# A change to a kernel

A Trainium2 kernel in raw Bass. Each change is traced through the code before it is run; then its result is given, and at the end why.

## The inputs

From the reference program:

~~~python
kernel_name = 'mk_conv_preact_d1_conv_nchw128_r4_14a504'
_drawn_inputs = setup_inputs
def setup_inputs(seed: int=0):
    np.random.seed(seed)
    _w = jnp.asarray
    def _rec_inputs():
        import jax
        import jax.numpy as jnp
        _gk = jax.random.key(seed)
        x = -0.0003957 + 1 * jax.random.normal(jax.random.fold_in(_gk, 1), (32, 32, 56, 56), jnp.float32)
        return x
    x = _rec_inputs()
    def _L0_conv_setup():
        import jax, jax.numpy as jnp
        import numpy as np
        DILATED_KS = (7, 7)
        SCALING = 1.0
        GROUPS = 1
        STRIDE = (1, 1)
        PADDING = (3, 3)
        def construct_kernel(weight, P):
            Hk, Wk = DILATED_KS
            lim_h, lim_w = (Hk // 2, Wk // 2)
            O, Cg, K = weight.shape
            ph = jnp.clip(P[0] * SCALING, -lim_h, lim_h) + lim_h
            pw = jnp.clip(P[1] * SCALING, -lim_w, lim_w) + lim_w
            ih = jnp.floor(ph).astype(jnp.int32)
            iw = jnp.floor(pw).astype(jnp.int32)
            rh = ph - ih
            rw = pw - iw
            cidx = jnp.broadcast_to(jnp.arange(Cg)[:, None], (Cg, K))
            kern = jnp.zeros((O, Cg, Hk, Wk), dtype=weight.dtype)
            corners = [(0, 0, (1 - rh) * (1 - rw)), (0, 1, (1 - rh) * rw), (1, 0, rh * (1 - rw)), (1, 1, rh * rw)]
            for di, dj, frac in corners:
                kern = kern.at[:, cidx, ih + di, iw + dj].add(weight * frac[None], mode='drop')
            return kern
        key = jax.random.key(seed)
        k1, k2, k3, k4 = jax.random.split(key, 4)
        x = jax.random.normal(k1, (32, 32, 56, 56), dtype=jnp.float32)
        weight = jax.random.normal(k2, (32, 32, 9), dtype=jnp.float32) * 0.05
        P = jax.random.normal(k3, (2, 32, 9), dtype=jnp.float32)
        bias = jax.random.normal(k4, (32,), dtype=jnp.float32) * 0.05
        return {'x': x, 'weight': weight, 'P': P, 'bias': bias}
    _L0_conv_all = _L0_conv_setup()
    _L0_conv_in = {k: v for k, v in _L0_conv_all.items() if k in ('weight', 'P', 'bias')}
    del _L0_conv_all
    return {'x': x, 'L0_conv_weight': _L0_conv_in['weight'], 'L0_conv_P': _L0_conv_in['P'], 'L0_conv_bias': _L0_conv_in['bias']}
def setup_inputs(seed=0):
    import zlib
    import numpy as np
    out = dict(_drawn_inputs(seed))
    spreads = {}
    factors = {}
    for name, (base, spread) in spreads.items():
        noise = np.random.default_rng([zlib.crc32(name.encode()), seed]).standard_normal(out[name].shape)
        drawn = base * np.exp(spread * noise) if base else spread * noise
        out[name] = jnp.asarray(drawn.astype(out[name].dtype))
    for name, factor in factors.items():
        out[name] = (out[name] * factor).astype(out[name].dtype)
    return out
~~~

## The kernel

This version passes the check below. Parts that the changes do not touch are left out, as marked.

~~~python
import concourse.bass as bass
from concourse import mybir
from contextlib import ExitStack
BATCH, CH, SIDE = 32, 32, 56
TAPS = 7
POINTS = 9
GROUPS = 4
ROWS = SIDE // GROUPS
PER = 2
UNITS = BATCH // PER
PLANE = ROWS * SIDE
PAD = TAPS // 2
WPAD = 64
QW = SIDE // 4
QS = QW + 1
N = PER * ROWS * QW
SLOTS = ROWS + 1
XLINES = PER * SLOTS
HALF = 64
# ... lines 20 to 22 left out
RING = 4
WINDOW = (2, 1, 0, 3)
STREAMS = [(1, 1), (1, 0), (1, 2), (0, 1), (0, 0), (0, 2), (2, 1), (2, 0), (2, 2)]
NS = len(STREAMS)
BATCHES = [(0, 1), (1, 2), (3, 1), (4, 2), (6, 1), (7, 2)]
THIRDS = 3
DIFFS = 4
NORMS = 2
OUTS = 7
NEWTON = 6
# ... lines 33 to 38 stand in the diff
    fp32 = mybir.dt.float32
    fp16 = mybir.dt.float16
    i32 = mybir.dt.int32
    ALU = mybir.AluOpType
    ACT = mybir.ActivationFunctionType
    AX = mybir.AxisListType
    ctx = ExitStack()
    with ctx:
        def sb(name, shape, dt):
            return ctx.enter_context(nc.sbuf_tensor(name, shape, dt))
        def ps(name, shape):
            return ctx.enter_context(nc.psum_tensor(name, shape, fp32))
        def sem(name):
            return ctx.enter_context(nc.semaphore(name))
        xraw = sb("xraw", [128, RING * PER, PLANE], fp32)
        junk = sb("junk", [128, 2, PER, PLANE], fp16)
        moments = sb("moments", [128, 2 * PER], fp32)
        ssq = moments[:, 0:PER]
        xsum = moments[:, PER:2 * PER]
        negmean = sb("negmean", [128, PER], fp32)
# ... lines 59 to 62 left out
        scale = sb("scale", [128, PER], fp32)
        offset = sb("offset", [128, PER], fp32)
        xn = sb("xn", [128, 2, 2, XLINES, WPAD // 2], fp32)
        d = sb("d", [128, 2, XLINES, WPAD // 2], fp32)
        e = sb("e", [128, 3, 2, XLINES, QS], fp32)
        xs = sb("xs", [128, 2, NS, 2, SLOTS, QS, PER], fp16)
        xb = sb("xb", [128, 2, NS, 2, SLOTS, QS, PER], fp16)
        m11 = sb("m11", [128, N], fp32)
        eo = sb("eo", [128, N, 2], fp32)
        part = sb("part", [128, 2, N, 2], fp32)
        result = sb("result", [128, 2, PER * PLANE], fp32)
        wnat = sb("wnat", [CH, CH * POINTS], fp32)
        pts = sb("pts", [CP, 2, CHUNKS], fp32)
# ... lines 76 to 82 stand in the diff
        cols = sb("cols", [CP, CHUNKS, 8, CH], fp32)
        kern = sb("kern", [128, 4, 2, 2, HALF], fp32)
        sums4 = sb("sums4", [128, 5, 2, 2, HALF], fp32)
        w = sb("w", [128, 2, NS, 2, 2, HALF], fp16)
        wmax = sb("wmax", [CH, 1], fp32)
        srow = sb("srow", [1, 5], fp32)
        scales = sb("scales", [128, 3], fp32)
        biascol = sb("biascol", [128, 1], fp32)
        ones = sb("ones", [1, 128], fp32)
        unused = sb("unused", [1, 1], fp32)
        zeros = sb("zeros", [128, 512], fp16)
        ps_eo = ps("ps_eo", [128, 2, 512])
        ps_x = ps("ps_x", [128, 2, 512])
        ps_y = ps("ps_y", [128, 2, 512])
        ps_s = ps("ps_s", [128, 512])
        ps_stat = ps("ps_stat", [128, 512])
        var_ps = ps_stat[:, 0:PER]
        mean_ps = ps_stat[:, PER:2 * PER]
        x_loaded = [sem(f"x_loaded_{r}") for r in range(RING)]
        stored = [sem("stored_even"), sem("stored_odd")]
        weights_loaded = sem("weights_loaded")
# ... lines 104 to 109 stand in the diff
        folded = sem("folded")
        var_ready = sem("var_ready")
        std_ready = sem("std_ready")
        newton = sem("newton")
        normalised = sem("normalised")
        last_group_normalised = sem("last_group_normalised")
        differenced = sem("differenced")
        hi_ready = sem("hi_ready")
        lo_ready = sem("lo_ready")
        conv_done = sem("conv_done")
# ... lines 120 to 126 stand in the diff
        ones_built = sem("ones_built")
        ident_built = sem("ident_built")
        zeros_built = sem("zeros_built")
        xn_zeroed = sem("xn_zeroed")
        ends_zeroed = sem("ends_zeroed")
        edges_zeroed = sem("edges_zeroed")
        hats = sem("hats")
        diag_ready = sem("diag_ready")
        cols_ready = sem("cols_ready")
        weights_turned = sem("weights_turned")
        wmax_ready = sem("wmax_ready")
        wmax_row = sem("wmax_row")
        srow_step = sem("srow_step")
        scales_in_psum = sem("scales_in_psum")
        scales_ready = sem("scales_ready")
        kern_in_psum = sem("kern_in_psum")
        kern_ready = sem("kern_ready")
        filt_summed = sem("filt_summed")
        whi_ready = sem("whi_ready")
        wlo_ready = sem("wlo_ready")
        marked = sem("marked")
        block = ctx.enter_context(nc.Block())
        def image(r, m):
            return xraw[:, r * PER + m, :]
# ... lines 151 to 169 stand in the diff
            return QS - 1 if STREAMS[s] in ((1, 1), (1, 2), (2, 1), (2, 2)) else QS
        def stream(s, par, count):
            i, j = STREAMS[s]
            if j != 1:
                return e[:, i].rearrange("p s (m n) q -> p s m (n q)", m=PER)
            src = xn[:, par, 0] if i == 1 else d[:, i // 2]
            return src[:, :, 1:2 * width(s):2].rearrange("p (m n) q -> p m n q", m=PER)
        def halves(par, n, s, count):
# ... lines 178 to 207 left out
        def _(sp):
            def load(u, r, groups=range(GROUPS)):
                for m in range(PER):
                    for g in groups:
                        fetch(sp, u, r, m, g)
            def store(u, par):
                sp.wait_ge(combined, OUTS * u + OUTS)
# ... lines 215 to 225 stand in the diff
                    u = it * RING + h
                    sp.wait_ge(seeded, 2 * u + 2)
                    sp.wait_ge(last_group_normalised, NORMS * u + NORMS)
                    load(u + RING, h)
                    store(u, h % 2)
            for u in range(UNITS - RING, UNITS - 1):
                store(u, u % 2)
            last_store(sp, 0)
            for par in range(2):
# ... lines 235 to 257 stand in the diff
            def root(u):
                act.wait_ge(var_ready, u + 1)
                act.activation(std[:, :], var[:, :], ACT.Sqrt).then_inc(std_ready, 1)
            def normalise(u, r, first=False):
                act.wait_ge(newton, NEWTON * (u + 1))
                if not first:
                    act.wait_ge(differenced, DIFFS * (u - 1))
                    act.wait_ge(hi_ready, NS * (u - 1))
                    act.wait_ge(lo_ready, NS * (u - 1))
# ... lines 267 to 271 left out
            def high(u, par, s, count, first=False):
                if s == 0:
                    act.wait_ge(normalised, NORMS * (u + 1))
                    act.wait_ge(last_group_normalised, NORMS * (u + 1))
                else:
                    act.wait_ge(differenced, DIFFS * u + {1: 1, 3: 2, 4: 3, 6: 2, 7: 4}[s])
                if not first:
                    act.wait_ge(conv_done, NS * (u - 2) + s + count)
                act.activation(halves(par, 0, s, count), stream(s, par, count), ACT.Copy).then_inc(hi_ready, count)
            def middle(u, first=False):
                act.wait_ge(conv_done, NS * u + 1)
                if not first:
                    act.wait_ge(combined, OUTS * (u - 1) + 1)
                act.activation(m11[:, :], bank(0), ACT.Identity, bias=biascol[:, 0:1],
                               scale=scales[:, 1:2]).then_inc(m11_ready, 1)
            def seed(u, r, k, first=False):
                if first:
                    act.wait_ge(marked, k + 1)
                else:
                    act.wait_ge(combined, OUTS * (u - 1) + (4, 7)[k])
# ... lines 292 to 344 stand in the diff
            for h in range(RING):
                u = UNITS - RING + h
                step(u, h, (u + 3) // RING, u + 1 < UNITS, u + 2 < UNITS, u + 3 < UNITS)
            last_store(act, 1)
        @block.vector
        def _(dve):
            def mean(u):
# ... lines 352 to 357 stand in the diff
            def rstd(u, first=False):
                dve.wait_ge(std_ready, u + 1)
                k = NEWTON * u
                dve.reciprocal(rinv[:, :], std[:, :]).then_inc(newton, 1)
                dve.wait_ge(newton, k + 1)
                dve.tensor_tensor(rtmp[:, :], rinv[:, :], rinv[:, :], ALU.mult).then_inc(newton, 1)
                dve.wait_ge(newton, k + 2)
                dve.tensor_tensor(rtmp[:, :], rtmp[:, :], var[:, :], ALU.mult).then_inc(newton, 1)
                dve.wait_ge(newton, k + 3)
# ... lines 367 to 377 left out
            def odd_differences(u, par):
                dve.wait_ge(normalised, NORMS * (u + 1))
                dve.wait_ge(last_group_normalised, NORMS * (u + 1))
                less(e[:, 1], xn[:, par, 0, :, 0:2 * QS:2], 2, xn[:, par, 0, :, 1:2 * QS:2])
            def differences(u, par):
                half = 2 * QS + 1
                dve.wait_ge(normalised, NORMS * (u + 1))
                dve.wait_ge(last_group_normalised, NORMS * (u + 1))
                even = xn[:, par, 1, :, 0:half]
                before = bass.AP(tensor=even.tensor, offset=even.offset - 1, ap=even.ap)
                less(d[:, :, :, 0:half], before, 1, xn[:, par, 0, :, 0:half])
            def second_differences(u, i):
                dve.wait_ge(differenced, DIFFS * u + 2)
                less(e[:, i], d[:, i // 2, :, 0:2 * QS:2], 2, d[:, i // 2, :, 1:2 * QS:2])
            def low(u, par, s, count):
                dve.wait_ge(hi_ready, NS * u + s + count)
                dve.tensor_tensor(halves(par, 1, s, count), stream(s, par, count), halves(par, 0, s, count),
                                  ALU.subtract).then_inc(lo_ready, count)
# ... lines 396 to 399 left out
            def outs_0(u):
                dve.wait_ge(conv_done, NS * u + 3)
                dve.wait_ge(m11_ready, u + 1)
                add(eo[:, :, :], pair_of(ps_eo), twice(m11[:, :]))
            def outs_1(u):
                dve.wait_ge(conv_done, NS * u + 4)
                dve.wait_ge(combined, OUTS * u + 1)
                add(part[:, 0], twice(bank(3)), eo[:, :, :])
            def outs_2(u, par, nth):
                dve.wait_ge(conv_done, NS * u + 6)
                dve.wait_ge(combined, OUTS * u + 2)
                dve.wait_ge(stored[par], LOAD * nth)
                for m in range(PER):
                    add(two_phases(result[:, par, PLANE * m:PLANE * (m + 1)], 0), pair_of(ps_x)[:, m::PER],
                        part[:, 0, m::PER])
            def outs_3(u):
                dve.wait_ge(conv_done, NS * u + 7)
                dve.wait_ge(combined, OUTS * u + 1)
                add(part[:, 1], twice(bank(6)), eo[:, :, :])
            def outs_4(u, par):
                dve.wait_ge(conv_done, NS * u + 9)
                dve.wait_ge(combined, OUTS * u + 5)
                for m in range(PER):
                    add(two_phases(result[:, par, PLANE * m:PLANE * (m + 1)], 1), pair_of(ps_y)[:, m::PER],
                        part[:, 1, m::PER])
            def step(u, h, nth, nxt, stats, early):
# ... lines 426 to 451 left out
                outs_4(u, h)
            dve.memset(zeros[:, :], 0.0).then_inc(zeros_built, 1)
            for n in range(16):
                g, r, t = n % 4, n // 4 % 2, n // 8
                dve.memset(offs[:, n:n + 1], -float(4 * t + WINDOW[g] - 1 + r)).then_inc(offs_built, 1)
            dve.memset(ones[:, :], 1.0).then_inc(ones_built, 1)
            dve.memset(xn[:, :, :, :, 0:1], 0.0).then_inc(xn_zeroed, 1)
            dve.memset(xn[:, :, :, :, 1 + SIDE // 2:WPAD // 2], 0.0).then_inc(xn_zeroed, 1)
# ... lines 460 to 466 stand in the diff
            for a, b, t in ((0, 16, 0), (16, 24, 1)):
                dve.scalar_tensor_tensor(hat[:, :, a:b], pts[:, t, :].unsqueeze(2).broadcast_to([CP, CHUNKS, b - a]),
                                         float(PAD), offs[:, a:b].unsqueeze(1).broadcast_to([CP, CHUNKS, b - a]),
                                         ALU.add, ALU.add).then_inc(hats, 1)
            dve.wait_ge(hats, 3)
            dve.scalar_tensor_tensor(hat[:, :, :], hat[:, :, :], -1.0, hat[:, :, :], ALU.mult, ALU.min
# ... lines 473 to 494 stand in the diff
            dve.tensor_scalar(srow[:, 0:1].bitcast(i32), srow[:, 1:2].bitcast(i32), 0x7F800000, None,
                              ALU.bitwise_and).then_inc(srow_step, 1)
            dve.wait_ge(srow_step, 3)
            dve.reciprocal(srow[:, 1:2], srow[:, 0:1]).then_inc(srow_step, 1)
            dve.wait_ge(srow_step, 4)
            dve.tensor_scalar(srow[:, 2:3], srow[:, 1:2], W_SCALE, None, ALU.mult).then_inc(srow_step, 1)
            dve.tensor_scalar(srow[:, 3:4], srow[:, 0:1], 1.0 / (W_SCALE * X_SCALE), None,
                              ALU.mult).then_inc(srow_step, 1)
# ... lines 503 to 516 stand in the diff
                dve.wait_ge(whi_ready, n + 1)
                src, dst = filters(n)
                dve.tensor_tensor(flat(w[:, 1, dst]), flat(src), flat(w[:, 0, dst]), ALU.subtract
# ... lines 520 to 548 stand in the diff
            for h in range(4):
                u = UNITS - 4 + h
# ... lines 551 to 560 stand in the diff
                               base=0, pattern=[[-1, CH]], channel_multiplier=1).then_inc(ident_built, 1)
            for n in range(8):
                j, q = n // 2, n % 2
                pool.memset(offs[:, 16 + n:17 + n], -float(4 * q + j)).then_inc(offs_built, 1)
            pool.memset(own[:, :], 0.0).then_inc(own_built, 1)
            for n in range(CHUNKS):
# ... lines 567 to 625 stand in the diff
            for k in range(CHUNKS):
# ... lines 627 to 676 stand in the diff
                pe.wait_ge(lo_ready, NS * u + s + 1)
# ... lines 678 to 699 stand in the diff
                    if s == 4:
                        if stats:
                            both_moments(u + 2, early)
                        pe.wait_ge(seeded, 2 * u + 1)
                    if s == 6:
                        pe.wait_ge(combined, OUTS * u + 2)
# ... lines 706 to 713 stand in the diff
            for h in range(4):
                u = UNITS - 4 + h
                step(u, u % 2, u // 2, u + 2 < UNITS, u + 3 < UNITS)
# ... lines 717 to 730 left out
~~~

## The check

Each version is built for the chip and then run in the instruction-level simulator with its race detector on. The run must end, and the outputs must be finite and agree with the reference within bounds. A version can fail by a data race, a semaphore race, a deadlock, NaN or inf, wrong values, a read of memory that it has not written, or a refusal by the build. The simulator fills memory that was never written with NaN and refuses most reads of bytes that still belong to an earlier tile. The race detector takes semaphore waits and drains, with what follows from them, as order. Queue order serves between TensorE's matmuls and transposes, except in the row-tile case below; on another engine it does not order a compute instruction's write after an earlier compute instruction's read, whatever the distance. It also counts as data races, when nothing orders them, two engines on one PSUM bank and 32-partition quadrant, reads included; two matmuls from different row tiles of one tiling mode into one bank and quadrant; and two Pool instructions in which different Q7 cores both read or both write the same 16 partitions, the cores being counted from each operand's start partition. A wait on an engine's compute instruction covers its earlier compute instructions. Most reads of SBUF or PSUM bytes last written under another tensor's name are refused, padding included.

## Change 1, to the kernel above

~~~diff
--- before.py
+++ after.py
@@ -33,6 +33,7 @@
 DMA = 16
 LOAD = PER * GROUPS * DMA
 SHIFTS = GROUPS * DMA
+PIECES = [(0, 1), (1, 2), (3, 1), (4, 2)]
 CHUNKS = 3
 CP = CH * CHUNKS
 def build(nc, x, weight, P, bias, out):
@@ -76,7 +77,6 @@
         offs = sb("offs", [CP, 24], fp32)
         hat = sb("hat", [CP, CHUNKS, 24], fp32)
         ident = sb("ident", [CH, CH], fp32)
-        eye = sb("eye", [128, 128], fp32)
         fold = sb("fold", [128, 128], fp32)
         own = sb("own", [CP, CH], fp32)
         diag = sb("diag", [CP, CHUNKS, 16, CH], fp32)
@@ -104,6 +104,13 @@
         points_loaded = sem("points_loaded")
         bias_loaded = sem("bias_loaded")
         shifted = [[sem(f"shifted_{'even' if par == 0 else 'odd'}_{b}") for b in range(THIRDS)] for par in range(2)]
+        image_loaded = sem("image_loaded")
+        image_summed = sem("image_summed")
+        image_folded = sem("image_folded")
+        image_mean = sem("image_mean")
+        third_loaded = sem("third_loaded")
+        piece_shifted = [sem(f"piece_shifted_{n}") for n in range(len(PIECES))]
+        piece_shifted_too = [sem(f"piece_shifted_too_{n}") for n in range(len(PIECES))]
         sum_ready = sem("sum_ready")
         negmean_ready = sem("negmean_ready")
         ssq_ready = sem("ssq_ready")
@@ -120,7 +127,6 @@
         m11_ready = sem("m11_ready")
         seeded = sem("seeded")
         combined = sem("combined")
-        eye_built = sem("eye_built")
         own_built = sem("own_built")
         fold_built = sem("fold_built")
         offs_built = sem("offs_built")
@@ -151,19 +157,36 @@
         def dram_rows(t, u, m, g):
             return t[bass.ds(u * PER + m, 1), :, GROUPS - 1 - g::GROUPS, :].rearrange("m c n w -> (m c) n w")
         def fetch(queue, u, r, m, g):
+            first, third = (isinstance(u, int) and (u, m) == (0, 0)), isinstance(u, int) and u == 2
             queue.dma_start(image(r, m)[32 * g:32 * g + 32, :].rearrange("c (n w) -> c n w", w=SIDE),
-                            dram_rows(x, u, m, g)).then_inc(x_loaded[r], DMA)
+                            dram_rows(x, u, m, g)).then_inc(
+                                image_loaded if first else third_loaded if third else x_loaded[r], DMA)
+        def loaded(r, nth):
+            return LOAD * (nth + 1) - {0: LOAD // PER, 2: LOAD}.get(r, 0)
         def mean_fold(u):
-            return (1, 3)[u] if isinstance(u, int) and u < 2 else u + 2
+            return (1, 3, 5)[u] if isinstance(u, int) and u < 3 else u + 3
         def var_fold(u):
-            return 2 if isinstance(u, int) and u == 0 else u + 3
+            return (2, 4)[u] if isinstance(u, int) and u < 2 else u + 4
+        def last_group(u, m):
+            return (xn[96:128, u % 2, :, SLOTS * m:SLOTS * m + ROWS, 1:1 + SIDE // 2],
+                    image(u % RING, m)[96:128, :].rearrange("p (n w k) -> p k n w", n=ROWS, k=2))
+        def shift(queue, par, s, count, groups, done):
+            line = QS * PER
+            run = count * 2 * SLOTS * line
+            src = xs[:, par, s:s + count].rearrange("p s a n q m -> p (s a n q m)")
+            dst = xb[:, par, s:s + count].rearrange("p s a n q m -> p (s a n q m)")
+            for g in groups:
+                past, k = divmod(WINDOW[g] + 2, GROUPS)
+                f = WINDOW.index(k)
+                queue.dma_start(dst[32 * g:32 * g + 32, 0:run - line * past],
+                                src[32 * f:32 * f + 32, line * past:run]).then_inc(done, DMA)
         def put(queue, u, par, m, g):
             queue.dma_start(dram_rows(out, u, m, g),
                             result[32 * g:32 * g + 32, par, PLANE * m:PLANE * (m + 1)].rearrange(
                                 "c (n w) -> c n w", w=SIDE)).then_inc(stored[par], DMA)
         def last_store(queue, first):
-            queue.wait_ge(combined, OUTS * UNITS)
             for m in range(PER):
+                queue.wait_ge(combined, OUTS * UNITS - PER + 1 + m)
                 for g in (first, first + 2):
                     put(queue, UNITS - 1, (UNITS - 1) % 2, m, g)
         def width(s):
@@ -215,11 +238,21 @@
                 for m in range(PER):
                     for g in range(GROUPS):
                         put(sp, u, par, m, g)
-            load(0, 0, (0, 1))
+            sp.dma_start(pts[:, :, :], P.rearrange("t c (a k) -> (c a) t k", a=CHUNKS)).then_inc(points_loaded, DMA)
+            sp.dma_start(wnat[:, :], weight.rearrange("o c k -> o (c k)")).then_inc(weights_loaded, DMA)
+            fetch(sp, 0, 0, 0, 0)
+            fetch(sp, 0, 0, 0, 1)
+            fetch(sp, 0, 0, 1, 0)
+            sp.wait_ge(image_loaded, LOAD // PER)
+            sp.wait_ge(x_loaded[0], loaded(0, 0))
             load(1, 1)
             sp.dma_start(biascol[:, :], bias.rearrange("(a c b) -> a c b", a=1, b=1)
                          .broadcast_to([GROUPS, CH, 1])).then_inc(bias_loaded, DMA)
-            load(2, 2)
+            sp.wait_ge(ends_zeroed, THIRDS + 1)
+            for n, (s, count) in enumerate(PIECES):
+                sp.wait_ge(hi_ready, s + count)
+                sp.wait_ge(lo_ready, s + count)
+                shift(sp, 0, s, count, (0, 2), piece_shifted[n])
             load(3, 3)
             with sp.Fori(0, UNITS // RING - 1) as it:
                 for h in range(RING):
@@ -235,23 +268,35 @@
                 sp.wait_ge(stored[par], LOAD * (UNITS // 2))
         @block.scalar
         def _(act):
-            for m in range(PER):
-                for g in (2, 3):
-                    fetch(act, 0, 0, m, g)
+            fetch(act, 0, 0, 0, 2)
+            fetch(act, 0, 0, 0, 3)
+            for g in (1, 2, 3):
+                fetch(act, 0, 0, 1, g)
             act.wait_ge(ones_built, 1)
             act.activation(unused[:, :], ones[:, 0:1], ACT.Sqrt)
             def sums(u, r, nth):
-                act.wait_ge(x_loaded[r], LOAD * (nth + 1))
-                if not isinstance(u, int) or u > 0:
-                    act.wait_ge(folded, mean_fold(u - 1))
+                if isinstance(u, int) and u == 2:
+                    act.wait_ge(third_loaded, LOAD)
+                else:
+                    act.wait_ge(x_loaded[r], loaded(r, nth))
+                act.wait_ge(folded, mean_fold(u - 1))
                 for m in range(PER):
                     last = act.activation(junk[:, r % 2, m, :], image(r, m), ACT.Identity, accum_out=xsum[:, m:m + 1])
                 last.then_inc(sum_ready, 1)
+            def first_sums():
+                act.wait_ge(image_loaded, LOAD // PER)
+                act.activation(junk[:, 0, 0, :], image(0, 0), ACT.Identity, accum_out=xsum[:, 0:1]
+                               ).then_inc(image_summed, 1)
+                act.wait_ge(x_loaded[0], loaded(0, 0))
+                act.activation(junk[:, 0, 1, :], image(0, 1), ACT.Identity, accum_out=xsum[:, 1:2]
+                               ).then_inc(sum_ready, 1)
             def squares(u, r):
-                act.wait_ge(negmean_ready, u + 1)
                 if not isinstance(u, int) or u > 0:
+                    act.wait_ge(negmean_ready, u + 1)
                     act.wait_ge(folded, var_fold(u - 1))
                 for m in range(PER):
+                    if isinstance(u, int) and u == 0:
+                        act.wait_ge((image_mean, negmean_ready)[m], 1)
                     last = act.activation(junk[:, r % 2, m, :], image(r, m), ACT.Square, bias=negmean[:, m:m + 1],
                                           accum_out=ssq[:, m:m + 1])
                 last.then_inc(ssq_ready, 1)
@@ -292,53 +337,71 @@
                 photo = xraw[:, PER * r:PER * (r + 1), :].rearrange("p m (n k) -> p m n k", k=4)[:, :, :, k::2]
                 act.activation(pair_of((ps_x, ps_y)[k]).rearrange("p (n m) k -> p m n k", m=PER), photo,
                                ACT.Copy, scale=scales[:, 2:3]).then_inc(seeded, 1)
-            def step(u, h, nth, nxt, stats, early, first=False, second=False):
+            def step(u, h, nth, nxt, stats, early):
                 a = 1 - h % 2
                 if nxt:
-                    high(u + 1, a, *BATCHES[0], first=first)
+                    high(u + 1, a, *BATCHES[0])
                 if stats:
                     squares(u + 2, (h + 2) % RING)
                 if nxt:
-                    high(u + 1, a, *BATCHES[1], first=first)
-                middle(u, first)
-                seed(u, h, 0, first)
+                    high(u + 1, a, *BATCHES[1])
+                middle(u)
+                for k in range(2):
+                    seed(u, h, k)
                 if early:
                     sums(u + 3, (h + 3) % RING, nth)
                 if nxt:
                     for batch in BATCHES[2:]:
-                        high(u + 1, a, *batch, first=first)
-                seed(u, h, 1, first)
+                        high(u + 1, a, *batch)
                 if stats:
                     root(u + 2)
                     normalise(u + 2, (h + 2) % RING)
-            sums(0, 0, 0)
+            first_sums()
             squares(0, 0)
             root(0)
+            act.wait_ge(kern_in_psum, 4)
+            act.wait_ge(scales_ready, 1)
+            act.activation(kern[:, :, :, 1, :].rearrange("p j q (r o) -> p r (j q) o", r=2),
+                           ps_x[:, :, 0:256].rearrange("p r (v o) -> p r v o", o=CH),
+                           ACT.Copy, scale=scales[:, 0:1]).then_inc(kern_ready, 1)
             act.wait_ge(xn_zeroed, 6)
             normalise(0, 0, first=True)
             def filter_high(n):
-                act.wait_ge(filt_summed, (3, 1, 0, 2, 0)[n])
+                act.wait_ge(filt_summed, (2, 1, 0, 3, 0)[n])
                 act.wait_ge(kern_ready, 2)
                 src, dst = filters(n)
                 act.activation(flat(w[:, 0, dst]), flat(src), ACT.Copy).then_inc(whi_ready, 1)
             act.wait_ge(edges_zeroed, 2)
             high(0, 0, *BATCHES[0], first=True)
             filter_high(0)
+            high(0, 0, *BATCHES[1], first=True)
             filter_high(1)
-            high(0, 0, *BATCHES[1], first=True)
+            filter_high(2)
             sums(1, 1, 0)
-            filter_high(2)
             filter_high(3)
+            high(0, 0, *BATCHES[2], first=True)
+            high(0, 0, *BATCHES[3], first=True)
+            squares(1, 1)
+            seed(0, 0, 0, first=True)
+            act.wait_ge(bias_loaded, DMA)
+            middle(0, first=True)
+            high(0, 0, *BATCHES[4], first=True)
             filter_high(4)
-            for batch in BATCHES[2:]:
-                high(0, 0, *batch, first=True)
-            squares(1, 1)
+            high(0, 0, *BATCHES[5], first=True)
             sums(2, 2, 0)
+            seed(0, 0, 1, first=True)
             root(1)
             normalise(1, 1, first=True)
-            act.wait_ge(bias_loaded, DMA)
-            for h in range(RING):
-                step(h, h, (h + 3) // RING, True, True, True, first=h == 0)
+            high(1, 1, *BATCHES[0], first=True)
+            squares(2, 2)
+            high(1, 1, *BATCHES[1], first=True)
+            sums(3, 3, 0)
+            for batch in BATCHES[2:]:
+                high(1, 1, *batch, first=True)
+            root(2)
+            normalise(2, 2)
+            for h in range(1, RING):
+                step(h, h, (h + 3) // RING, True, True, True)
             with act.Fori(1, UNITS // RING - 1) as it:
                 for h in range(RING):
                     step(it * RING + h, h, it + (h + 3) // RING, True, True, True)
@@ -352,6 +415,12 @@
                 dve.wait_ge(folded, mean_fold(u))
                 dve.wait_ge(newton, NEWTON * u)
                 dve.tensor_copy(negmean[:, :], mean_ps).then_inc(negmean_ready, 1)
+            def first_mean():
+                dve.wait_ge(image_folded, 1)
+                dve.tensor_copy(negmean[:, 0:1], ps_y[:, 0, 0:1]).then_inc(image_mean, 1)
+            def first_means():
+                dve.wait_ge(folded, 1)
+                dve.tensor_copy(negmean[:, 1:2], mean_ps[:, 1:2]).then_inc(negmean_ready, 1)
             def spread(u):
                 dve.wait_ge(folded, var_fold(u))
                 dve.tensor_scalar(var[:, :], var_ps, -1.0, EPS, ALU.mult, ALU.add).then_inc(var_ready, 1)
@@ -460,7 +529,7 @@
             for par in range(2):
                 dve.memset(xn[:, par, :, ::SLOTS, 1:1 + SIDE // 2], 0.0).then_inc(xn_zeroed, 1)
                 dve.memset(xn[96:128, par, :, ROWS::SLOTS, 1:1 + SIDE // 2], 0.0).then_inc(xn_zeroed, 1)
-            dve.wait_ge(points_loaded, 2 * DMA)
+            dve.wait_ge(points_loaded, DMA)
             dve.tensor_scalar(pts[:, :, :], pts[:, :, :], -float(PAD), float(PAD), ALU.max, ALU.min).then_inc(hats, 1)
             dve.wait_ge(hats, 1)
             dve.wait_ge(offs_built, 16 + 8)
@@ -473,22 +542,30 @@
                                      ).then_inc(hats, 1)
             dve.wait_ge(hats, 4)
             dve.tensor_scalar(hat[:, :, :], hat[:, :, :], 1.0, 0.0, ALU.add, ALU.max).then_inc(hats, 1)
+            dve.wait_ge(hats, 5)
+            dve.wait_ge(own_built, 1 + CHUNKS)
+            def diagonal(k):
+                dve.tensor_tensor(diag[:, k], hat[:, k, 0:16].unsqueeze(2).broadcast_to([CP, 16, CH]),
+                                  own[:, :].unsqueeze(1).broadcast_to([CP, 16, CH]), ALU.mult
+                                  ).then_inc(diag_ready, 1)
+            def columns(k):
+                dve.tensor_tensor(cols[:, k], ps_s[0:CP, CH * k:CH * k + CH].unsqueeze(1).broadcast_to([CP, 8, CH]),
+                                  hat[:, k, 16:24].unsqueeze(2).broadcast_to([CP, 8, CH]), ALU.mult
+                                  ).then_inc(cols_ready, 1)
+            diagonal(0)
             dve.wait_ge(weights_loaded, DMA)
             dve.tensor_reduce(wmax[:, :], wnat[:, :], AX.X, ALU.max, apply_absolute_value=True
                               ).then_inc(wmax_ready, 1)
-            dve.wait_ge(hats, 5)
-            dve.wait_ge(own_built, 1 + CHUNKS)
             dve.wait_ge(weights_turned, 1)
-            for k in range(CHUNKS):
-                dve.tensor_tensor(diag[:, k], hat[:, k, 0:16].unsqueeze(2).broadcast_to([CP, 16, CH]),
-                                  own[:, :].unsqueeze(1).broadcast_to([CP, 16, CH]), ALU.mult
-                                  ).then_inc(diag_ready, 1)
-                dve.tensor_tensor(cols[:, k], ps_s[0:CP, CH * k:CH * k + CH].unsqueeze(1).broadcast_to([CP, 8, CH]),
-                                  hat[:, k, 16:24].unsqueeze(2).broadcast_to([CP, 8, CH]), ALU.mult
-                                  ).then_inc(cols_ready, 1)
-            mean(0)
+            columns(0)
+            diagonal(1)
+            columns(1)
+            diagonal(2)
+            columns(2)
+            first_mean()
             dve.wait_ge(wmax_row, 1)
-            dve.tensor_reduce(srow[:, 0:1], ps_stat[0:1, 8:8 + CH], AX.X, ALU.max).then_inc(srow_step, 1)
+            dve.tensor_reduce(srow[:, 0:1], ps_y[0:1, 1, 0:CH], AX.X, ALU.max).then_inc(srow_step, 1)
+            first_means()
             dve.wait_ge(srow_step, 1)
             dve.tensor_scalar(srow[:, 1:2], srow[:, 0:1], 2.0 ** -60, None, ALU.max).then_inc(srow_step, 1)
             dve.wait_ge(srow_step, 2)
@@ -503,14 +580,16 @@
             dve.tensor_scalar(srow[:, 4:5], srow[:, 1:2], W_SCALE * X_SCALE, None, ALU.mult).then_inc(srow_step, 1)
             dve.wait_ge(scales_in_psum, 1)
             dve.tensor_copy(scales[:, :], ps_s[:, 128:131]).then_inc(scales_ready, 1)
-            dve.wait_ge(scales_ready, 1)
             spread(0)
             rstd(0, first=True)
-            for t, pair in enumerate((ps_eo, ps_x)):
-                dve.wait_ge(kern_in_psum, 2 * t + 2)
-                dve.tensor_scalar(kern[:, :, :, t, :].rearrange("p j q (r o) -> p r (j q) o", r=2),
-                                  pair[:, :, 0:256].rearrange("p r (v o) -> p r v o", o=CH),
-                                  scales[:, 0:1], None, ALU.mult).then_inc(kern_ready, 1)
+            dve.wait_ge(newton, NEWTON)
+            dve.tensor_scalar(*last_group(0, 1), scale[96:128, 1:2], offset[96:128, 1:2], ALU.mult, ALU.add
+                              ).then_inc(last_group_normalised, 1)
+            dve.wait_ge(kern_in_psum, 2)
+            dve.wait_ge(scales_ready, 1)
+            dve.tensor_scalar(kern[:, :, :, 0, :].rearrange("p j q (r o) -> p r (j q) o", r=2),
+                              ps_eo[:, :, 0:256].rearrange("p r (v o) -> p r v o", o=CH),
+                              scales[:, 0:1], None, ALU.mult).then_inc(kern_ready, 1)
             def filter_sum(n, o, a, b):
                 dve.tensor_tensor(flat(o), flat(a), flat(b), ALU.add).then_inc(filt_summed, 1)
             def filter_low(n):
@@ -520,29 +599,49 @@
                                   ).then_inc(wlo_ready, 1)
             dve.wait_ge(kern_ready, 2)
             filter_sum(0, sums4[:, 0:2], kern[:, 0::2], kern[:, 1::2])
-            filter_sum(1, sums4[:, 2:4], kern[:, 0:2], kern[:, 2:4])
             dve.wait_ge(filt_summed, 1)
-            filter_sum(2, sums4[:, 4:5], sums4[:, 0:1], sums4[:, 1:2])
+            filter_sum(1, sums4[:, 4:5], sums4[:, 0:1], sums4[:, 1:2])
             odd_differences(0, 0)
-            differences(0, 0)
             low(0, 0, *BATCHES[0])
             filter_low(0)
             low(0, 0, *BATCHES[1])
             filter_low(1)
+            filter_sum(2, sums4[:, 2:4], kern[:, 0:2], kern[:, 2:4])
+            differences(0, 0)
             second_differences(0, 0)
+            low(0, 0, *BATCHES[2])
+            mean(1)
+            low(0, 0, *BATCHES[3])
+            filter_low(2)
+            filter_low(3)
             second_differences(0, 2)
-            mean(1)
-            for batch in BATCHES[2:4]:
-                low(0, 0, *batch)
-            for n in (2, 3, 4):
-                filter_low(n)
-            for batch in BATCHES[4:]:
-                low(0, 0, *batch)
+            outs_0(0)
+            low(0, 0, *BATCHES[4])
+            filter_low(4)
+            low(0, 0, *BATCHES[5])
+            outs_1(0)
             spread(1)
             rstd(1)
+            outs_2(0, 0, 0)
+            odd_differences(1, 1)
             mean(2)
-            for u in range(2):
-                step(u, u, 0, True, True, True)
+            dve.wait_ge(lo_ready, NS)
+            differences(1, 1)
+            low(1, 1, *BATCHES[0])
+            low(1, 1, *BATCHES[1])
+            outs_3(0)
+            second_differences(1, 0)
+            second_differences(1, 2)
+            outs_4(0, 0)
+            low(1, 1, *BATCHES[2])
+            low(1, 1, *BATCHES[3])
+            spread(2)
+            rstd(2)
+            mean(3)
+            low(1, 1, *BATCHES[4])
+            low(1, 1, *BATCHES[5])
+            dve.wait_ge(lo_ready, 2 * NS)
+            step(1, 1, 0, True, True, True)
             with dve.Fori(1, UNITS // 2 - 2) as it:
                 for h in range(2):
                     step(it * 2 + h, h, it, True, True, True)
@@ -551,10 +650,6 @@
                 step(u, u % 2, u // 2, u + 1 < UNITS, u + 2 < UNITS, u + 3 < UNITS)
         @block.gpsimd
         def _(pool):
-            for t in range(2):
-                pool.dma_start(pts[:, t, :], P[t:t + 1].rearrange("t c (a k) -> (t c a) k", a=CHUNKS)
-                               ).then_inc(points_loaded, DMA)
-            pool.dma_start(wnat[:, :], weight.rearrange("o c k -> o (c k)")).then_inc(weights_loaded, DMA)
             pool.memset(ident[:, :], 0.0).then_inc(ident_built, 1)
             pool.wait_ge(ident_built, 1)
             pool.affine_select(out=ident[:, :], in_=ident[:, :], compare_op=ALU.not_equal, fill=1.0,
@@ -567,59 +662,60 @@
                 pool.wait_ge(own_built, n + 1)
                 pool.affine_select(out=own[:, :], in_=own[:, :], compare_op=ALU.not_equal, fill=1.0,
                                    base=-n, pattern=[[-CHUNKS, CH]], channel_multiplier=1).then_inc(own_built, 1)
-            pool.memset(eye[:, :], 0.0).then_inc(eye_built, 1)
-            for n, k in enumerate(range(1 - GROUPS, GROUPS)):
-                pool.wait_ge(eye_built, n + 1)
-                pool.affine_select(out=eye[:, :], in_=eye[:, :], compare_op=ALU.not_equal, fill=1.0,
-                                   base=32 * k, pattern=[[-1, 128]], channel_multiplier=1).then_inc(eye_built, 1)
-            pool.wait_ge(eye_built, 2 * GROUPS)
-            pool.tensor_scalar(fold[:, :], eye[:, :], -1.0 / (SIDE * SIDE), None, ALU.mult).then_inc(fold_built, 1)
+            pool.wait_ge(own_built, 1 + CHUNKS)
+            for g in range(GROUPS):
+                if g:
+                    pool.wait_ge(fold_built, g)
+                pool.tensor_scalar(fold[32 * g:32 * g + 32, :].rearrange("p (a c) -> p a c", c=CH),
+                                   ident[:, :].unsqueeze(1).broadcast_to([CH, GROUPS, CH]),
+                                   -1.0 / (SIDE * SIDE), None, ALU.mult).then_inc(fold_built, 1)
+            pool.wait_ge(fold_built, GROUPS)
             for par in range(2):
                 pool.memset(xs[:, par, 0::6, :, :, QS - 1, :].rearrange("p s a n m -> p s (a n) m"), 0.0
                             ).then_inc(edges_zeroed, 1)
             for b in range(THIRDS):
                 pool.memset(xb[:, :, 3 * b + 2, 1, SLOTS - 1], 0.0).then_inc(ends_zeroed, 1)
-            def shift(u, par, b):
+            pool.memset(xb[:, 0, 0:4:3, 1, SLOTS - 1], 0.0).then_inc(ends_zeroed, 1)
+            def shift_batch(u, par, b):
                 pool.wait_ge(hi_ready, NS * u + 3 * b + 3)
                 pool.wait_ge(lo_ready, NS * u + 3 * b + 3)
-                line = QS * PER
-                run = 3 * 2 * SLOTS * line
-                src = xs[:, par, 3 * b:3 * b + 3].rearrange("p s a n q m -> p (s a n q m)")
-                dst = xb[:, par, 3 * b:3 * b + 3].rearrange("p s a n q m -> p (s a n q m)")
-                for g in (0, 2, 1, 3):
-                    past, k = divmod(WINDOW[g] + 2, GROUPS)
-                    f = WINDOW.index(k)
-                    pool.dma_start(dst[32 * g:32 * g + 32, 0:run - line * past],
-                                   src[32 * f:32 * f + 32, line * past:run]).then_inc(shifted[par][b], DMA)
-            def normalise(u):
+                shift(pool, par, 3 * b, 3, (0, 2, 1, 3), shifted[par][b])
+            def normalise(u, images=range(PER)):
                 pool.wait_ge(newton, NEWTON * (u + 1))
                 if u > 1:
                     pool.wait_ge(differenced, DIFFS * (u - 1))
                     pool.wait_ge(hi_ready, NS * (u - 1))
                     pool.wait_ge(lo_ready, NS * (u - 1))
-                for m in range(PER):
-                    pool.tensor_scalar(xn[96:128, u % 2, :, SLOTS * m:SLOTS * m + ROWS, 1:1 + SIDE // 2],
-                                       image(u % RING, m)[96:128, :].rearrange("p (n w k) -> p k n w", n=ROWS, k=2),
-                                       scale[96:128, m:m + 1], offset[96:128, m:m + 1], ALU.mult, ALU.add
-                                       ).then_inc(last_group_normalised, 1)
-            pool.wait_ge(ends_zeroed, THIRDS)
+                for m in images:
+                    pool.tensor_scalar(*last_group(u, m), scale[96:128, m:m + 1], offset[96:128, m:m + 1],
+                                       ALU.mult, ALU.add).then_inc(last_group_normalised, 1)
+            pool.wait_ge(x_loaded[0], loaded(0, 0))
+            for m in range(PER):
+                for g in range(GROUPS):
+                    fetch(pool, 2, 2, m, g)
+            pool.wait_ge(ends_zeroed, THIRDS + 1)
             pool.wait_ge(xn_zeroed, 6)
-            normalise(0)
-            for u in range(UNITS):
-                shift(u, u % 2, 0)
-                if u == 0:
-                    shift(u, u % 2, 1)
+            normalise(0, (0,))
+            for n, (s, count) in enumerate(PIECES):
+                pool.wait_ge(hi_ready, s + count)
+                pool.wait_ge(lo_ready, s + count)
+                shift(pool, 0, s, count, (1, 3), piece_shifted_too[n])
+            shift_batch(0, 0, 2)
+            normalise(1)
+            for u in range(1, UNITS):
+                shift_batch(u, u % 2, 0)
                 if u + 1 < UNITS:
                     normalise(u + 1)
-                if u:
-                    shift(u, u % 2, 1)
-                shift(u, u % 2, 2)
+                shift_batch(u, u % 2, 1)
+                shift_batch(u, u % 2, 2)
         @block.tensor
         def _(pe):
+            def warm(count):
+                for n in range(count):
+                    last = pe.matmul(ps_y[:, n % 2, 0:N], zeros[:, 0:128], zeros[:, 0:N], start=True, stop=True)
+                return last
             pe.wait_ge(zeros_built, 1)
-            for n in range(8):
-                last = pe.matmul(ps_y[:, n % 2, 0:N], zeros[:, 0:128], zeros[:, 0:N], start=True, stop=True)
-            last.then_inc(marked, 1)
+            warm(12)
             pe.wait_ge(weights_loaded, DMA)
             pe.wait_ge(ident_built, 2)
             by_point = wnat[:, :].rearrange("o (p k) -> o k p", k=CHUNKS)
@@ -627,50 +723,62 @@
                 last = pe.matmul(ps_s[0:CP, CH * k:CH * k + CH], by_point[:, k], ident[:, :], start=True, stop=True)
             last.then_inc(weights_turned, 1)
             pe.wait_ge(wmax_ready, 1)
-            pe.matmul(ps_stat[0:1, 8:8 + CH], wmax[:, :], ident[:, :], start=True, stop=True).then_inc(wmax_row, 1)
-            def fold_columns(a, b):
+            pe.matmul(ps_y[0:1, 1, 0:CH], wmax[:, :], ident[:, :], start=True, stop=True).then_inc(wmax_row, 1)
+            def fold_columns(into, a, b):
                 for p in (0, HALF):
-                    last = pe.matmul(ps_stat[p:p + HALF, a:b], fold[:, p:p + HALF], moments[:, a:b],
+                    last = pe.matmul(into[p:p + HALF, :], fold[:, p:p + HALF], moments[:, a:b],
                                      start=True, stop=True)
-                last.then_inc(folded, 1)
+                return last
             def mean(u):
                 pe.wait_ge(sum_ready, u + 1)
                 pe.wait_ge(negmean_ready, u)
-                fold_columns(PER, 2 * PER)
+                pe.wait_ge(var_ready, u)
+                fold_columns(mean_ps, PER, 2 * PER).then_inc(folded, 1)
             def variance(u):
                 pe.wait_ge(ssq_ready, u + 1)
-                fold_columns(0, PER)
+                pe.wait_ge(var_ready, u)
+                fold_columns(var_ps, 0, PER).then_inc(folded, 1)
             def both_moments(u, mean_too=True):
                 pe.wait_ge(ssq_ready, u + 1)
                 pe.wait_ge(var_ready, u)
                 if mean_too:
                     pe.wait_ge(sum_ready, u + 2)
                     pe.wait_ge(negmean_ready, u + 1)
-                fold_columns(0, 2 * PER if mean_too else PER)
-            pe.wait_ge(ones_built, 1)
+                b = 2 * PER if mean_too else PER
+                fold_columns(ps_stat[:, 0:b], 0, b).then_inc(folded, 1)
             for k in range(CHUNKS):
                 pe.wait_ge(diag_ready, k + 1)
                 pe.wait_ge(cols_ready, k + 1)
-                if k == CHUNKS - 1:
-                    pe.wait_ge(fold_built, 1)
-                    pe.wait_ge(wmax_ready, 1)
-                    mean(0)
                 for n in range(4):
+                    if (k, n) == (1, 0):
+                        pe.wait_ge(fold_built, GROUPS)
+                        pe.wait_ge(image_summed, 1)
+                        fold_columns(ps_y[:, 0, 0:1], PER, PER + 1).then_inc(image_folded, 1)
+                    if (k, n) == (1, 1):
+                        pe.wait_ge(sum_ready, 1)
+                        fold_columns(mean_ps[:, 1:2], PER + 1, 2 * PER).then_inc(folded, 1)
+                    if (k, n) == (2, 0):
+                        pe.wait_ge(ones_built, 1)
+                        pe.wait_ge(srow_step, 7)
+                        pe.matmul(ps_s[:, 128:131], ones[:, :], srow[:, 2:5], start=True, stop=True
+                                  ).then_inc(scales_in_psum, 1)
+                    if (k, n) == (2, 2):
+                        variance(0)
                     last = pe.matmul((ps_eo, ps_x)[n // 2][:, n % 2, 0:256],
                                      diag[:, k, 4 * n:4 * n + 4, :].rearrange("p g c -> p (g c)"),
                                      cols[:, k].rearrange("p v o -> p (v o)"), start=k == 0, stop=k == CHUNKS - 1)
                     if k == CHUNKS - 1:
                         last.then_inc(kern_in_psum, 1)
-            pe.wait_ge(srow_step, 7)
-            pe.matmul(ps_s[:, 128:131], ones[:, :], srow[:, 2:5], start=True, stop=True).then_inc(scales_in_psum, 1)
-            variance(0)
             pe.wait_ge(kern_ready, 2)
             pe.wait_ge(scales_ready, 1)
             for k in range(2):
                 last = pe.matmul(ps_x[:, k, 0:N], zeros[:, 0:128], zeros[:, 0:N], start=True, stop=True)
             last.then_inc(marked, 1)
-            mean(1)
-            both_moments(1)
+            warm(6)
+            pe.wait_ge(normalised, NORMS)
+            warm(6)
+            pe.wait_ge(lo_ready, 1)
+            warm(8).then_inc(marked, 1)
             def convolve(u, par, s, nth):
                 i, j = STREAMS[s]
                 pe.wait_ge(whi_ready, FILTER_OF[s])
@@ -678,22 +786,27 @@
                 into = bank(s).rearrange("p (n q) -> p n q", n=ROWS)
                 order = [(n, q, t) for n in range(3) for q in range(2 if s < NS - 1 else 1) for t in range(2)]
                 fresh = s not in (4, 5, 7, 8)
+                piece = [p for p, _ in PIECES].index(s) if nth is None and s in (0, 1, 3, 4) else None
                 for c, (n, q, t) in enumerate(order):
                     if n == 2 and order[c - 1][0] == 1:
                         pe.wait_ge(wlo_ready, FILTER_OF[s])
                     wide = min(QW, width(s) - q)
                     for p, xs_or_xb in ((HALF, xs), (0, xb)):
-                        if c == 0 and p == 0 and s % 3 == 0:
-                            pe.wait_ge(shifted[par][s // 3], SHIFTS * (nth + 1))
+                        if c == 0 and p == 0 and piece is not None:
+                            pe.wait_ge(piece_shifted[piece], SHIFTS // 2)
+                            pe.wait_ge(piece_shifted_too[piece], SHIFTS // 2)
+                        elif c == 0 and p == 0 and s % 3 == 0:
+                            pe.wait_ge(shifted[par][s // 3], SHIFTS * (1 if nth is None else
+                                                                       nth if par == 0 and s < 6 else nth + 1))
                         moving = xs_or_xb[:, par, s, n % 2, t:t + ROWS, q:q + wide, :]
                         last = pe.matmul(into[p:p + HALF, :, 0:PER * wide], w[:, n // 2, s, q, t, :],
                                          moving.rearrange("p n q m -> p n (q m)"),
                                          start=fresh and c == 0, stop=c == len(order) - 1,
                                          skip_group_check=not fresh)
                 last.then_inc(conv_done, 1)
-            def step(u, par, nth, stats, early, first=False):
+            def step(u, par, nth, stats, early):
                 for s in range(NS):
-                    if s == 0 and not first:
+                    if s == 0:
                         pe.wait_ge(combined, OUTS * (u - 1) + 5)
                     if s == 3:
                         pe.wait_ge(m11_ready, u + 1)
@@ -706,8 +819,35 @@
                     if s == 7:
                         pe.wait_ge(seeded, 2 * u + 2)
                     convolve(u, par, s, nth)
-            for u in range(2):
-                step(u, u, 0, True, True, first=u == 0)
+            for s in range(NS):
+                if s == 1:
+                    mean(1)
+                if s == 3:
+                    pe.wait_ge(m11_ready, 1)
+                if s == 4:
+                    variance(1)
+                    pe.wait_ge(seeded, 1)
+                if s == 6:
+                    pe.wait_ge(combined, 2)
+                if s == 7:
+                    mean(2)
+                    pe.wait_ge(seeded, 2)
+                convolve(0, 0, s, None)
+            for s in range(NS):
+                if s == 0:
+                    pe.wait_ge(combined, 5)
+                if s == 2:
+                    both_moments(2)
+                if s == 3:
+                    pe.wait_ge(m11_ready, 2)
+                if s == 4:
+                    pe.wait_ge(seeded, 3)
+                if s == 6:
+                    pe.wait_ge(combined, OUTS + 2)
+                if s == 7:
+                    both_moments(3)
+                    pe.wait_ge(seeded, 4)
+                convolve(1, 1, s, 0)
             with pe.Fori(1, UNITS // 2 - 2) as it:
                 for h in range(2):
                     step(it * 2 + h, h, it, True, True)
~~~

### Trace

1. Hunks in order.
   - Constants: `PIECES` added. `eye` and `eye_built` dropped. 13 semaphores added.
   - Helpers: `fetch`, `loaded`, `mean_fold`, `var_fold`, `last_group`, `shift`, `last_store`.
   - Sync queue: loads P and weight, part of unit 0, units 1 and 3, and the even piece shifts.
   - Scalar: `first_sums`, half of `kern`, both seeds right after `middle` in `step`, and unit 0's step written out.
   - Vector: `first_mean`, `first_means`, the last group of image 1, filter sums reordered, unit 0 written out.
   - Pool: `fold` built from `ident`, unit 2 fetched, one more `xb` memset, odd piece shifts.
   - Tensor: `warm`, the first early fold into ps_y, scales earlier, shift counts, units 0 and 1 written out.

2. Load counts. LOAD is 128. `image_loaded` gets g0 and g1 from sync, g2 and g3 from scalar: 64 = LOAD//PER. `x_loaded[0]` gets image 1 from one sync and three scalar fetches: 64 = `loaded(0, 0)`. Unit 4 needs 256-64 = 192, which is 64+128. Unit 2 goes to `third_loaded`; unit 6 needs `loaded(2, 1)` = 128, its own load. Could load(4) blur a wait for 64? Its issue waits for `seeded` 2 and `last_group_normalised` 2, which follow scalar's and Pool's waits. These counts agree.

3. Points and weights. P as `(c a) t k` gives [96,2,3], matching `pts`, in one DMA; `points_loaded` waits 16. Fold: `fold[32g+i, 32a+c]` = ident[i,c] scaled, the former repeated identity. Pool's `own_built` wait of 4 covers the earlier `ident` writes, and PE waits for `fold_built` 4. Every input starts at partition 0 and the four outputs are disjoint, so among these four no two cores share partitions the wrong way; the `own_built` wait of 4 before them and the `fold_built` wait of 4 after them order them against Pool's other writes.

4. First means. PE at (1,0) writes ps_y bank 0 after `image_summed`; vector reads after `image_folded`. Bank 1 holds the wmax row, read after `wmax_row`. Can `warm(6)` hit those reads? It follows `kern_ready` 2, whose vector increment comes after both reads. At (1,1) `folded` becomes 1, and `first_means` reads ps_stat. `variance(0)` writes that bank only after `ssq_ready` 1, which needs `negmean_ready` 1 from that read.

5. Fold numbers: mean 0 → 1, var 0 → 2, mean 1 → 3, var 1 → 4, mean 2 → 5, then pairs: both(2) → 6, both(3) → 7. `mean_fold` gives 1, 3, 5, 6, 7 and `var_fold` 2, 4, 6, 7. Matching. In `mean`, `var_ready` u keeps ps_stat from being written during the earlier variance read.

6. Scales. `srow_step` 7 follows the third `columns` in vector order, so the ps_s write at (2,0) meets no reader. From PE's `for k` loop vector needs only the folds at (1,0) and (1,1) to reach srow, and `weights_turned` and `wmax_row` come before that loop, so there is no cycle. `kern` halves are disjoint, and scalar reads ps_x after `kern_in_psum` 4. The zero matmuls into ps_x follow `kern_ready` 2.

7. Vector's `last_group(0, 1)`. Its first line, 15, was also zeroed by vector; is that write ordered? `dve.wait_ge(newton, NEWTON)` covers the earlier memsets and the scale and offset. The image is ordered through `std_ready`. Two increments, one Pool and one vector, make 2. Pool's third follows `lo_ready` 9, which lies behind both.

8. Filter sums: whole sum is now second and `2:4` third; `(2, 1, 0, 3, 0)` matches. Scalar's `filter_high(3)` needs sum 3, placed on vector after `filter_low(1)`, whose `whi_ready` 2 was already issued.

9. Pieces. Group shifts are past = 1, 0, 0, 1. A piece ending at s = 0 or 3 leaves its last slot for groups 0 and 3; the new memset `xb[:, 0, 0:4:3, 1, SLOTS - 1]` writes these, and s = 2 and 5 were covered already. The old source there was the next stream's zero row, so zero is the same value. Both queues wait for `ends_zeroed` 4. Each piece semaphore gets two DMAs, 32 = SHIFTS//2. Batches 0 and 1 of parity 0 start at unit 2, hence `nth`; batch 2 includes unit 0, hence `nth + 1`. Reuse at unit 2 is ordered by `conv_done`, after PE's piece waits.

10. Unit 0 schedule, sought for a cycle. Vector's `mean(1)` needs PE's fold before s = 1, which needs stream 0 and `sum_ready` 2; scalar issues `sums(1)` after `filter_high(2)`. `squares(1)` then runs, and `seed` 0 needs `marked` 1 on ps_x. `middle` needs `conv_done` 1, opening s = 3. `variance(1)` precedes s = 4, and `spread(1)` follows `outs_1`, which needs only s = 3. `mean(2)` at s = 7 needs `var_ready` 2 and `sum_ready` 3, both reachable. `seed` 1 needs `marked` 2, after `lo_ready` 1.

11. Does `odd_differences(1, 1)` overwrite `e` while `low` still reads it? `last_group_normalised` 4 comes from Pool after `lo_ready` 9, and scalar's reads precede `normalised` 4. `differences(1, 1)` has the same cover. Then PE's unit 1 takes both(2) at s = 2, needing `sum_ready` 4; `sums(3)` precedes it on scalar, with load 3 issued after the pieces, which need only streams 0 to 5.

12. both(3) at s = 7 needs `sums(4)`, after the seeds of unit 1 in `step`; `seed` 1 needs `combined` 7, `outs_4(0)`. In a middle unit that wait is on `outs_4(u-1)`, last in vector's previous step, whose scalar inputs precede it. Vector's `step` body is left out, so whether its `spread` could stand ahead of `outs_1` is not seen; the written-out units place it after `outs_1`.

13. Last store: `OUTS * UNITS - PER + 1 + m` is 111 then 112. The 111th increment is `outs_4` of image 0, and earlier phases precede it. Space shrinks by `eye`.

14. Weighed: no printed line yields a fault. The riskiest new access is the shared `last_group_normalised` with vector writing `xn`, closed by `dve.wait_ge(newton, NEWTON)` and the wait for 2. The remaining doubt is the unseen vector step. The forecast is a pass.

Verdict before the run: it passes the check (chance of passing: 77 in 100).

### Result

The version passed the check. It also gave the right result on a Trainium2 chip.

## Why change 1 passed

A near version failed with a data race:

~~~text
PsumBankConflict: PSUM bank conflict (core 0): DVE READ(ps_stat) and the earlier PE WRITE(ps_stat) both use PSUM bank 7, partitions 0-31, and nothing orders them: the earlier instruction is PE instruction #24 and engine DVE is only synchronized with PE instructions through #22.
Prior Instruction I-2387 :  PE Matmult wait:S[sum_ready]>=1 out=[dt.float32@ps_stat_set+3:[[512, 64], [1, 1]]] in=[dt.float32@moments_set+3:[[4, 128], [1, 1]], dt.float32@fold_set:[[128, 128], [1, 64]]] start_tensor_calc=True stop_tensor_calc=True tile_size=(128, 64) tile_position=(0, 0) 
[cut]
~~~

From that version to this one (the hunks that bear on the fault; 7 others are left out):

~~~diff
--- before.py
+++ after.py
@@ -417,5 +418,5 @@
             def first_mean():
                 dve.wait_ge(image_folded, 1)
-                dve.tensor_copy(negmean[:, 0:1], mean_ps[:, 0:1]).then_inc(image_mean, 1)
+                dve.tensor_copy(negmean[:, 0:1], ps_y[:, 0, 0:1]).then_inc(image_mean, 1)
             def first_means():
                 dve.wait_ge(folded, 1)
@@ -564,5 +565,5 @@
             first_mean()
             dve.wait_ge(wmax_row, 1)
-            dve.tensor_reduce(srow[:, 0:1], ps_stat[0:1, 8:8 + CH], AX.X, ALU.max).then_inc(srow_step, 1)
+            dve.tensor_reduce(srow[:, 0:1], ps_y[0:1, 1, 0:CH], AX.X, ALU.max).then_inc(srow_step, 1)
             first_means()
             dve.wait_ge(srow_step, 1)
@@ -720,8 +724,8 @@
             last.then_inc(weights_turned, 1)
             pe.wait_ge(wmax_ready, 1)
-            pe.matmul(ps_stat[0:1, 8:8 + CH], wmax[:, :], ident[:, :], start=True, stop=True).then_inc(wmax_row, 1)
-            def fold_columns(a, b):
+            pe.matmul(ps_y[0:1, 1, 0:CH], wmax[:, :], ident[:, :], start=True, stop=True).then_inc(wmax_row, 1)
+            def fold_columns(into, a, b):
                 for p in (0, HALF):
-                    last = pe.matmul(ps_stat[p:p + HALF, a:b], fold[:, p:p + HALF], moments[:, a:b],
+                    last = pe.matmul(into[p:p + HALF, :], fold[:, p:p + HALF], moments[:, a:b],
                                      start=True, stop=True)
                 return last
@@ -748,8 +754,8 @@
                         pe.wait_ge(fold_built, GROUPS)
                         pe.wait_ge(image_summed, 1)
-                        fold_columns(PER, PER + 1).then_inc(image_folded, 1)
+                        fold_columns(ps_y[:, 0, 0:1], PER, PER + 1).then_inc(image_folded, 1)
                     if (k, n) == (1, 1):
                         pe.wait_ge(sum_ready, 1)
-                        fold_columns(PER + 1, 2 * PER).then_inc(folded, 1)
+                        fold_columns(mean_ps[:, 1:2], PER + 1, 2 * PER).then_inc(folded, 1)
                     if (k, n) == (2, 0):
                         pe.wait_ge(ones_built, 1)
~~~

The tightest place is the split first mean. PE issues the image-1 fold at `(k, n) == (1, 1)` behind `sum_ready` 1, while vector has waited only for `image_folded`.

In the near version both folds, the `first_mean` read and the `wmax` row read all used `ps_stat`, bank 7. No PE wait there followed vector's reads. The message fits: PE #24 waits `sum_ready`>=1 and writes `ps_stat`, and vector is synchronized only through #22. Counting 12 warm-ups, 3 turns, 1 row, 4 products and 2 fold halves, #22 ends the `image_folded` pair. The message does not name which vector read; it is `first_mean` or the `tensor_reduce`, the latter likely if the printed quadrant 0-31 is the whole overlap.

Now `ps_y[:, 0, 0:1]` and `ps_y[0:1, 1, 0:CH]` put those reads in other banks. PE's next `ps_y` writes, `warm(6)`, follow `kern_ready` 2, whose vector increment comes after both. Of the three early reads `first_means` alone still uses `ps_stat`, after `folded` 1; `variance(0)` writes there only after `ssq_ready`, behind `negmean_ready`.

The deciding rule, in the message and the Trainium skill's PSUM page: two engines on one bank and quadrant must be ordered, even at different columns.

The trace in hindsight. The forecast was right. Step 4 decided it: it places the first fold in `ps_y` bank 0 and the row in bank 1, orders `warm(6)` behind `kern_ready` 2 and closes `variance(0)` through `negmean_ready`. It never set the (1, 1) fold against the reads of `first_mean` and of the `wmax` row, one of which is the read in the near version's message, and step 14 named `last_group_normalised` as riskiest instead. Step 12 rested on left-out lines, the vector `step` body; the pass settles for the simulator that its `spread` causes no deadlock, and the chip run gave the right result.

To carry over. When one PSUM fold is split into two with separate semaphores, check whether the second write shares a bank and quadrant with a read that waits only for the first, different columns included.
